# A change to a kernel

A Trainium2 kernel in raw Bass. Each change is traced through the code before it is run; then its result is given, and at the end why.

## The inputs

From the reference program:

~~~python
kernel_name = 'mk_hybrid_d1_jaxref_r8_f5af06'
~~~

The reference program's inputs, by name, type and shape:

~~~text
L0_attn_a_x: float32 [8, 512, 128]
L0_attn_a_norm_w: float32 [128]
L0_attn_a_Wq: float32 [128, 128]
L0_attn_a_Wk: float32 [128, 128]
L0_attn_a_Wv: float32 [128, 128]
L0_attn_a_Wqf: float32 [8, 16]
L0_attn_a_Wkf: float32 [8, 16]
L0_attn_a_Wout: float32 [256, 128]
L0_attn_b_xk: float32 [4, 128, 128]
L0_attn_b_xv: float32 [4, 128, 128]
L0_attn_b_time_decay: float32 [128, 1]
L0_attn_b_time_first: float32 [128, 1]
L0_attn_b_time_mix_k: float32 [1, 1, 128]
L0_attn_b_time_mix_v: float32 [1, 1, 128]
L0_attn_b_time_mix_r: float32 [1, 1, 128]
L0_attn_b_Wk: float32 [128, 128]
L0_attn_b_Wv: float32 [128, 128]
L0_attn_b_Wr: float32 [128, 128]
L0_attn_b_Wo: float32 [128, 128]
L0_ffn_router_w: float32 [128, 8]
L0_ffn_router_b: float32 [8]
L0_ffn_w1: float32 [8, 128, 1024]
L0_ffn_w2: float32 [8, 512, 128]
~~~

## The kernel

This version passes the check below. Parts that the changes do not touch are left out, as marked.

~~~python
import concourse.bass as bass
from concourse import mybir
from contextlib import ExitStack
import itertools
F32 = mybir.dt.float32
BF16 = mybir.dt.bfloat16
I32 = mybir.dt.int32
U32 = mybir.dt.uint32
ALU = mybir.AluOpType
ACT = mybir.ActivationFunctionType
AX = mybir.AxisListType
P = 128
B = 8
T = 512
TPB = T // P
NT = B * TPB
# ... lines 17 to 26 left out
E = 8
# ... lines 28 to 37 left out
Q_COPIES = [(0, slice(0, 3)), (1, slice(3, 5)), (2, slice(5, 6))]
K_COPIES = [(0, slice(0, 4, 3)), (0, slice(5, 6)), (1, slice(1, 5, 3)), (2, slice(2, 3))]
class Chain:
    def __init__(self, engine, sem):
        self.engine, self.sem, self.base, self.n = engine, sem, 0, 0
    def at(self, base):
        self.base, self.n = base, 0
    def link(self, ins):
        self.n += 1
        ins.then_inc(self.sem, 1)
        self.engine.wait_ge(self.sem, self.base + self.n)
LN = 4
LNT = NT // LN
# ... lines 51 to 58 left out
def build(nc, x_in, norm_w, Wq, Wk, Wv, Wqf, Wkf, Wout, xk_in, xv_in, time_decay, time_first,
# ... lines 60 to 64 left out
    with ExitStack() as ctx:
        def sb(name, shape, dt=F32):
            return ctx.enter_context(nc.sbuf_tensor(name, shape, dt))
        X = sb("X", [P, NT, P])
# ... lines 69 to 71 left out
        rstd = sb("rstd", [P, NT])
        stats = sb("stats", [P, NT, 6])
        half = sb("half", [P, NT])
        router = Router(nc, ctx, router_w, router_b)
# ... lines 76 to 79 left out
        spent = build_attention(nc, x_tiles, norm_w, Wq, Wk, Wv, Wqf, Wkf, Wout, X, ident, identb, mv, rstd, stats, half,
                                router, weights, xn_dram["ffn1"])
        xn = sb("xn", [P, NT, P + 1])
        mixing = Mixing(nc, ctx, time_decay, time_first, (mix_k, mix_v, mix_r), (Wk_b, Wv_b, Wr_b, Wo_b))
        build_route(nc, "ffn1", X, xn, ident, mv, rstd, stats, half, router, tokens, expert,
                    pmax, xn_dram["ffn1"], weights, mixing, spent)
        build_experts(nc, "ffn1", ident, weights.w1s, weights.w2s, expert, tokens, xn_dram["ffn1"], x2_dram,
                      (X, x2_dram, xn, ident, mv, rstd, stats, half, mixing))
        build_route(nc, "ffn2", X, xn, ident, mv, rstd, stats, half, router, tokens, expert,
                    pmax, xn_dram["ffn2"])
        build_experts(nc, "ffn2", ident, weights.w1s, weights.w2s, expert, tokens, xn_dram["ffn2"], out_rows)
class Router:
    def __init__(self, nc, ctx, router_w, router_b):
        def sb(n, shape):
            return ctx.enter_context(nc.sbuf_tensor(f"router_{n}", shape, F32))
        self.rw, self.rb, self.logit = sb("rw", [P, E]), sb("rb", [P, E]), sb("logit", [P, NT, E])
        self.loaded = ctx.enter_context(nc.semaphore("router_loaded"))
        self.rows = [ctx.enter_context(nc.semaphore(f"token_rows{u}")) for u in range(2)]
        self.router_w, self.router_b = router_w, router_b
    def load(self, sp):
        sp.dma_start(self.rw[:], self.router_w).then_inc(self.loaded, 16)
        sp.dma_start(self.rb[:], self.router_b.partition_broadcast(P)).then_inc(self.loaded, 16)
class ExpertWeights:
    def __init__(self, nc, ctx, w1, w2):
# ... lines 104 to 107 left out
        self.loaded = ctx.enter_context(nc.semaphore("weights_loaded"))
        self.w1, self.w2 = w1, w2
    def load(self, sp):
        for e in range(E):
            sp.dma_start(self.w1s[:, e, :, :].rearrange("p a n -> p (a n)"), self.w1[e]).then_inc(self.loaded, 16)
            sp.dma_start(self.w2s[:, e, :, :], self.w2[e].rearrange("(k p) n -> p k n", p=P)).then_inc(self.loaded, 16)
class Mixing:
    def __init__(self, nc, ctx, time_decay, time_first, mixes, weights):
        def sb(n, shape):
            return ctx.enter_context(nc.sbuf_tensor(f"rwkv_{n}", shape, F32))
        self.raw, self.mix = sb("wraw", [P, 4, P]), sb("mix", [P, 3])
        self.td, self.tf = sb("td", [P, 1]), sb("tf", [P, 1])
        self.loaded = ctx.enter_context(nc.semaphore("rwkv_loaded"))
        self.decay, self.first, self.mixes, self.weights = time_decay, time_first, mixes, weights
    def load(self, sp):
        for k, w in enumerate(self.weights):
            sp.dma_start(self.raw[:, k, :], w).then_inc(self.loaded, 16)
        for k, m in enumerate(self.mixes):
            sp.dma_start(self.mix[:, k:k + 1], m.rearrange("a b c -> c (a b)")).then_inc(self.loaded, 16)
        sp.dma_start(self.td[:], self.decay).then_inc(self.loaded, 16)
        sp.dma_start(self.tf[:], self.first).then_inc(self.loaded, 16)
# ... lines 129 to 131 left out
def plan():
# ... lines 133 to 142 left out
    def both_banks(kind, b):
        jobs.append((kind, b, 0, 0, 4))
    def bankless(kind, b):
        jobs.append((kind, b, 0, 0, 0))
    for b in range(B):
        behind, after, ahead = b > 0, b + 1 < B, b + 2 < B
        for n in range(UNITS):
            jobs.append(("unit", b, n, 0, 0))
            if b == 0 and 3 <= n < 7:
                jobs.append(("max", 0, 2 * n - 6, 0, 4))
            jobs.append(("unit", b, n, 1, 2))
            if b == 0 and 3 <= n < 7:
                jobs.append(("max", 0, 2 * n - 5, 0, 4))
            if n == 0 and behind:
                extra("negmax", b, 0)
            if n == 0 and ahead:
                extra("turn", b + 2, 0)
            if n in (1, 3) and behind:
                for half in range(2):
                    extra("norm", b - 1, n - 1 + half)
            if n == (2 if behind else 1) and ahead:
                extra("proj", b + 2, 0)
                extra("proj", b + 2, 1)
# ... lines 166 to 173 stand in the diff
            if n == 7 and behind:
# ... lines 175 to 184 stand in the diff
                extra("back", b, 0)
            if (b, n) == (0, 12):
                extra("wturn", 0, 0)
            if (b, n) == (0, 13):
                extra("wlogit", 0, 0)
            if n >= 8 and after:
                jobs.append(("max", b + 1, n - 8, 0, 4))
    jobs += [("norm", B - 1, 2, 0, 4), ("norm", B - 1, 3, 0, 5), ("back", B - 1, 1, 0, 0), ("out", B - 1, 0, 0, 2)]
    bankless("stat", B - 1)
    bankless("xn", B - 1)
    return jobs
def build_attention(nc, x_tiles, norm_w, Wq, Wk, Wv, Wqf, Wkf, Wout, X, ident, identb, mv, rstd, stats, half,
                    router, weights, rows_dram):
    LIN = [[(0, 0)], [(1, 0)], [(2, 0), (3, 2 * P)]]
    NL = 4 * len(LIN)
    NU = NL + 4
    RP = 4
    LAG = 3
    SUM = 16
    RESIDUAL_AT = (2, 5, 8, 10)
    AWAKE = 44
    GROUPS = [(0, 4), (4, 8), (8, 16), (16, 24), (24, 32)]
    group_of = [next(g for g, (lo, hi) in enumerate(GROUPS) if b * TPB < hi) for b in range(B)]
# ... lines 208 to 211 left out
    with ExitStack() as ctx:
        def sb(name, shape, dt=F32):
            return ctx.enter_context(nc.sbuf_tensor(name, shape, dt))
# ... lines 215 to 219 left out
        sc = ctx.enter_context(nc.psum_tensor("scores", [P, 6, T], F32))
# ... lines 221 to 238 left out
        nm = sb("nm", [NP * NW, 2, PARTS, P], BF16)
        nr = sb("nr", [NP * NW, P])
        sums_sb = sb("sums_sb", [P, 2, 2, T])
        den, rden = sb("den", [P, 2, TPB * H // 2]), sb("rden", [P, 2, TPB * H // 2])
        ytok = sb("ytok", [P, 2, TPB, P])
        yT = sb("yT", [P, 2, T])
        wo = sb("wo", [P, 2, P + E])
        wq, wk, wv = sb("wq", [P, P]), sb("wk", [P, P]), sb("wv", [P, P + E])
        nw = sb("nw", [P, 1])
        wqfT, wkfT = sb("wqfT", [FEAT, HD]), sb("wkfT", [FEAT, HD])
        qrep, krep = sb("qrep", [FEAT, HD, H]), sb("krep", [FEAT, HD, H])
        wqp, wkp = sb("wqp", [P, P]), sb("wkp", [P, P])
        wkpT, wk2 = sb("wkpT", [P, P]), sb("wk2", [P, P])
        same = sb("same", [P, H])
        one = sb("one", [P, 1])
        feat = sb("feat", [P, P])
        t1, hs = sb("t1", [P, NT]), sb("hs", [P, NT])
# ... lines 256 to 262 stand in the diff
        pch, vch = sem("pool_steps"), sem("dve_steps")
        stat_s, scale_s, resid_s = sem("stats_done"), sem("scales_done"), sem("residual_ready")
        weights_s, feat_s, wkpT_s, wk2_s = sem("weights_ready_q"), sem("feat_done"), sem("wkpT_ready"), sem("wk2_ready")
        feat_ps, wkpT_ps, wk2_ps = sem("feat_psum"), sem("wkpT_psum"), sem("wk2_psum")
        hn_s, hnT_s, hT_s = sem("hn_ready"), sem("hnT_psum"), sem("hT_ready")
        proj_s, v_s = sem("proj_psum"), sem("v_psum")
        part1_s, rest_s, parts_s = sem("first_part"), sem("rest_ready"), sem("parts_ready")
        vready, vmoved = sem("v_spread"), sem("v_moved")
        stored, q_loaded, k_loaded, k2_loaded = (both(n) for n in ("parts_stored", "q_loaded", "k_loaded", "k2_loaded"))
        k_stored, q_first, k2_first = both("k_parts_stored"), sem("q_first_heads"), sem("k2_first_heads")
        nm_stored, nm_loaded = both("negmax_stored"), both("negmax_loaded")
        masked_s = sem("lin_masked")
        mjob, tjob, ujob, njob, bjob, ojob = (sem(n) for n in (
            "max_scores", "negmax_transposed", "unit_scores", "sums_transposed", "y_transposed", "out_ready"))
        maxed, split_s, exped, normed, backed, added = (sem(n) for n in (
            "max_done", "negmax_split", "weights_ready", "normalised", "yT_ready", "out_added"))
        pv_s, copied = sem("unit_summed"), sem("sums_copied")
        pe_go, sp_go = sem("pe_goes"), sem("sp_goes")
        rmean_ps, rwc_s, woT_ps, woT_s, wlogit_ps, wlogit_s = (sem(n) for n in (
            "router_mean_psum", "router_centred", "wout_turned", "woutT_ready", "wout_router_psum", "wout_router_ready"))
        rstat_s, rscale_s, rcopy_s, rxn_s, raw_s = (sem(n) for n in (
# ... lines 284 to 288 left out
        def quarters(bank):
            return wide(bank).rearrange("p (t c) -> p t c", c=2 * P)
# ... lines 291 to 294 left out
        def masks(b, n):
            return 2 * (b * NL + n) + 2
# ... lines 297 to 299 left out
        def _(sp):
            def load_x(g):
                lo, hi = GROUPS[g]
                sp.dma_start(X[:, lo:hi, :], x_tiles[:, lo:hi, :]).then_inc(x_in_s[g], 16)
            def store(b, n, copied_in):
                u = b % 2
                copies_of = K_COPIES if n else Q_COPIES
                for part, ms in copies_of:
                    if part == 0 and ms == copies_of[0][1]:
                        sp.wait_ge(part1_s, 3 * b + n + 1)
                    if part == 1:
                        sp.wait_ge(parts_s, 3 * b + n + 1)
                    to = parts_dram[n, b, ms].rearrange("m r t -> r m t")
                    sp.dma_start(to, parts[:, u, n, part].unsqueeze(1).broadcast_to([P, to.shape[1], T])).then_inc(copied_in[u], 16)
# ... lines 314 to 317 left out
            def load_heads(n, lo, dst, loaded):
                src = parts_dram[n, 0].rearrange("m (d x g h) t -> x (m d) g (h t)", x=2, g=2, h=NP // 2)
                for hh in range(2):
                    rows = slice(hh * HALF, hh * HALF + ROWS)
                    sp.dma_start(dst[rows].rearrange("r (g h) t -> r g (h t)", g=2)[:, :, T * lo:T * (lo + 2)],
                                 src[hh][:, :, T * lo:T * (lo + 2)]).then_inc(loaded, 16)
            def load(b, n, dst, loaded):
                src = parts_dram[n, b].rearrange("m (d x h) t -> x (m d) (h t)", x=2, h=NP)
                for hh in range(2):
                    rows = slice(hh * HALF, hh * HALF + ROWS)
                    sp.dma_start(dst(rows), src[hh]).then_inc(loaded[b % 2], 16)
                    if b >= 2:
                        sp.wait_ge(loaded[b % 2], LOADED * (b // 2) + 16 * hh + 16)
            def load_q(b):
                u = b % 2
                load(b, 0, lambda rows: qs[u][rows, :, :].rearrange("r h t -> r (h t)"), q_loaded)
            def load_k(b):
                u = b % 2
                load(b, 2, lambda rows: ks[u][rows, WIN:], k_loaded)
            def load_k2(b):
                u = b % 2
                load(b, 1, lambda rows: k2s[u][rows, :, :].rearrange("r h t -> r (h t)"), k2_loaded)
# ... lines 340 to 342 left out
                sp.dma_start(negmax_dram[b], nm[:, u].rearrange("k c q -> k (c q)")).then_inc(nm_stored[u], 16)
                sp.wait_ge(nm_stored[u], 16 * (b // 2 + 1))
                rows = negmax_dram[b].rearrange("(h k) (c f q) -> h f c k q", h=2, f=2, q=WIN)
                for hh in range(2):
                    lo = HALF * hh + ROWS
                    for f in range(2):
                        sp.dma_start(qs[u][lo:lo + PARTS, :, :].rearrange("c m (w f q) -> c f (m w) q", f=2, q=WIN)[:, f],
                                     rows[hh, f]).then_inc(nm_loaded[u], 16)
            def store_rows(b):
                sp.wait_ge(rxn_s, b + 1)
                sp.wait_ge(rcopy_s, b + 1)
                sp.dma_start(rows_dram.rearrange("(p t) d -> p t d", p=P)[:, b * TPB:b * TPB + TPB, :],
                             rows[:, b % 2]).then_inc(router.rows[b % 2], 16)
            load_x(0)
            for dst, src in ((wq, Wq), (wk, Wk), (wv, Wv)):
                sp.dma_start(dst[:, 0:P], src).then_inc(w_in_s, 16)
            sp.dma_start(nw[:], norm_w.rearrange("(p a) -> p a", a=1)).then_inc(w_in_s, 16)
# ... lines 360 to 368 stand in the diff
                    sp.dma_start(wo[lo:lo + SUM, :, 0:P], Wout.rearrange("(k g y r) n -> g y r k n", k=2, g=4, y=2)[g, y])\
                        .then_inc(wo_s, 16)
            store(0, 0, stored)
            store(0, 1, stored)
            sp.wait_ge(stored[0], SPLIT)
            load_heads(1, 0, k2s[0], k2_first)
            load_heads(0, 0, qs[0], q_first)
            store(0, 2, k_stored)
            sp.wait_ge(k2_first, LOADED)
            sp.wait_ge(q_first, LOADED)
            sp.wait_ge(k_stored[0], SPLIT_K)
            sp.wait_ge(pads_s, 1)
            load_k(0)
            sp.wait_ge(k_loaded[0], LOADED)
            load_heads(0, 2, qs[0], q_loaded[0])
            sp.wait_ge(q_loaded[0], LOADED)
            load_heads(1, 2, k2s[0], k2_loaded[0])
            sp.wait_ge(k2_loaded[0], LOADED)
            store_all(1)
            sp.wait_ge(stored[1], SPLIT)
            sp.wait_ge(k_stored[1], SPLIT_K)
            load_q(1)
            sp.wait_ge(pads_s, 2)
            load_k(1)
            negmax(0)
            load_k2(1)
            for b in range(B):
                if b:
                    negmax(b)
                if b + 2 < B:
                    store_all(b + 2)
                    sp.wait_ge(stored[b % 2], SPLIT * (b // 2 + 2))
# ... lines 401 to 419 stand in the diff
            def scales(g):
                part = slice(*GROUPS[g])
                pool.wait_ge(stat_s, g + 1)
                ch.link(nc.gpsimd.tensor_scalar(t1[:, part], mv[:, part, 1], 1.0 + EPS_RMS, EPS_RMS * EPS_LN, ALU.mult, ALU.add))
                nc.gpsimd.tensor_tensor(hs[:, part], t1[:, part], half[:, part], ALU.pow).then_inc(scale_s, 1)
            nc.gpsimd.memset(one[:], 1.0).then_inc(one_s, 1)
            nc.gpsimd.memset(half[:], -0.5)
            nc.gpsimd.memset(mean[:], 1.0 / P)
            ch.link(nc.gpsimd.memset(same[:], 0.0))
            ch.link(nc.gpsimd.memset(ident[:], 0.0))
            nc.gpsimd.affine_select(out=ident[:], in_=ident[:], compare_op=ALU.not_equal, fill=1.0,
                                    base=0, pattern=[[-1, P]], channel_multiplier=1)
            for d in range(HD):
                ch.link(nc.gpsimd.affine_select(out=same[:], in_=same[:], compare_op=ALU.not_equal, fill=0.5,
                                                base=-H * d, pattern=[[-1, H]], channel_multiplier=1))
            ch.link(nc.gpsimd.tensor_copy(identb[:], ident[:]))
            nc.gpsimd.memset(hT[:, :, 0:WIN], 0.0).then_inc(const_s, 1)
# ... lines 437 to 440 left out
                                     [:, :, s, SUM * s + HD:SUM * s + HD + 1], 1.0).then_inc(vpad_s[u], 1)
            scales(0)
            scales(1)
            scales(2)
            pad_values(0)
            ch.link(nc.gpsimd.memset(maskq[:], 0.0))
            for lo in (0, WIN):
                m = maskq[lo:lo + WIN, :, :]
                ch.link(nc.gpsimd.affine_select(out=m, in_=m, compare_op=ALU.is_ge, fill=NEG, base=0,
                                                pattern=[[0, NW], [1, P]], channel_multiplier=-1))
                ch.link(nc.gpsimd.affine_select(out=m, in_=m, compare_op=ALU.is_ge, fill=NEG, base=WIN,
                                                pattern=[[0, NW], [-1, P]], channel_multiplier=1))
            nc.gpsimd.memset(maskq[:, 0, 0:WIN], NEG).then_inc(maskq_s, 1)
            nc.gpsimd.memset(rows[:, :, :, P], 0.0).then_inc(column_s, 1)
            pad_values(1)
            for kind, b, n, a, slot in jobs:
                if kind == "v":
# ... lines 458 to 464 stand in the diff
                        ch.link(nc.gpsimd.tensor_copy(values(u, 0, s)[WIN:], values(u, 1, s)[0:WIN]))
                        ch.link(nc.gpsimd.tensor_copy(values(u, 0, s)[0:WIN, 1:], values(u, 1, s)[WIN:, 0:TPB - 1]))
                    pool.sem_inc(vmoved, 1)
                if kind == "unit" and n < NL:
                    pool.wait_ge(exped, scores_read(b, n, a))
                    for kc, col in LIN[n % len(LIN)]:
                        m = prob[:, n % RP, a, :].rearrange("p (h n) -> p h n", h=2)[:, :, col:col + P]
                        sel = nc.gpsimd.affine_select(out=m, in_=m, compare_op=ALU.is_ge, fill=0.0, base=0,
                                                      pattern=[[0, 2], [1, P]], channel_multiplier=-1)
                    sel.then_inc(masked_s, 1)
                if (kind, b, a) == ("unit", 0, 1) and n in (4, 7):
                    scales(3 if n == 4 else 4)
                if (kind, b, a) == ("unit", 0, 1) and n in RESIDUAL_AT:
                    part = slice(8 * RESIDUAL_AT.index(n), 8 * RESIDUAL_AT.index(n) + 8)
                    ch.link(nc.gpsimd.tensor_scalar(rstd[:, part], mv[:, part, 1], EPS_LN, None, ALU.add))
                    ch.link(nc.gpsimd.tensor_tensor(rstd[:, part], rstd[:, part], half[:, part], ALU.pow))
                    ch.link(nc.gpsimd.tensor_scalar(shift[:, part], mv[:, part, 0], -1.0, None, ALU.mult))
                    ch.link(nc.gpsimd.tensor_tensor(shift[:, part], shift[:, part], rstd[:, part], ALU.mult))
                    ch.link(nc.gpsimd.tensor_scalar(gain[:, part], rstd[:, part], 1.0, None, ALU.add))
                    ch.link(nc.gpsimd.tensor_tensor(unscale[:, part], t1[:, part], hs[:, part], ALU.mult))
                    ch.link(nc.gpsimd.tensor_tensor(unscale[:, part], unscale[:, part], gain[:, part], ALU.mult))
                if kind == "stat":
                    part = slice(b * TPB, b * TPB + TPB)
                    pool.wait_ge(rstat_s, b + 1)
                    ch.link(nc.gpsimd.tensor_scalar(rstd[:, part], mv[:, part, 1], EPS_LN, None, ALU.add))
                    nc.gpsimd.tensor_tensor(rstd[:, part], rstd[:, part], half[:, part], ALU.pow).then_inc(rscale_s, 1)
                    if b >= 2:
                        pool.wait_ge(router.rows[b % 2], 16 * (b // 2))
                    nc.gpsimd.tensor_copy(rows[:, b % 2, :, P + 1:], X[:, part, :]).then_inc(rcopy_s, 1)
                if (kind, n, a) == ("unit", NL, 0):
                    pool.wait_ge(hn_s, b + 1)
                    for t in range(b * TPB, b * TPB + TPB):
                        r = nc.gpsimd.tensor_scalar(X[:, t, :], X[:, t, :], gain[:, t:t + 1], shift[:, t:t + 1],
                                                    ALU.mult, ALU.add)
                    r.then_inc(resid_s, 1)
        @block.scalar
        def _(act):
            act.wait_ge(one_s, 1)
            for u in range(2):
                nc.scalar.activation(ks[u][:], one[:].broadcast_to([P, WIN + NP * T]), ACT.Copy).then_inc(pads_s, 1)
            for kind, b, n, a, slot in jobs:
# ... lines 506 to 524 left out
                if kind == "v":
# ... lines 526 to 529 left out
                    for s in range(2):
                        nc.scalar.activation(values(u, 1, s), quarters(slot)[:, :, 0:P].rearrange("p t (h s d) -> p s t h d", s=2, d=HD)[:, s],
                                             ACT.Copy).then_inc(vready, 1)
                    nc.scalar.activation(hr[:, b * TPB:b * TPB + TPB, :], quarters(slot)[:, :, P:P + E], ACT.Copy).then_inc(vready, 1)
# ... lines 534 to 553 left out
        def _(dve):
            V = nc.vector
            ch = Chain(dve, vch)
            def statistics(g):
                lo, hi = GROUPS[g]
                dve.wait_ge(x_in_s[g], 16)
                for t in range(lo, hi):
                    st = V.bn_stats(stats[:, t, :], X[:, t, :])
# ... lines 562 to 565 left out
            def tokens_in(b):
# ... lines 567 to 569 left out
                for t in range(TPB):
                    k = b * TPB + t
                    h = V.tensor_scalar(hn[:, b % 2, t, :], X[:, k, :], mv[:, k, 0:1], hs[:, k:k + 1], ALU.subtract,
                                        ALU.mult)
# ... lines 574 to 584 left out
            for dst, w in ((wqp, wq), (wkp, wk)):
                V.tensor_scalar(dst[:].rearrange("p (d h) -> p h d", h=H), w[:].rearrange("p (h d) -> p h d", d=HD),
                                nw[:], None, ALU.mult)
            V.tensor_scalar(wv[:, 0:P], wv[:, 0:P], nw[:], None, ALU.mult)
            V.tensor_copy(qrep[:], wqfT[:].unsqueeze(2).broadcast_to([FEAT, HD, H]))
            V.tensor_copy(krep[:], wkfT[:].unsqueeze(2).broadcast_to([FEAT, HD, H])).then_inc(weights_s, 1)
            statistics(1)
            for kind, b, n, a, slot in jobs:
                u = b % 2
                ps = sc[:, slot, :]
                if kind == "feat":
                    dve.wait_ge(const_s, 1)
                    dve.wait_ge(feat_ps, 1)
                    V.tensor_tensor(feat[:].rearrange("p (d h) -> p d h", h=H), ps[:, 0:P].rearrange("p (d h) -> p d h", h=H),
                                    same[:].unsqueeze(1).broadcast_to([P, HD, H]), ALU.mult).then_inc(feat_s, 1)
# ... lines 600 to 612 left out
                    statistics(3)
                if (kind, b, n) == ("proj", 1, 2):
                    statistics(4)
                if kind == "negmax":
                    dve.wait_ge(tjob, b + 1)
                    tr = ps[0:NP * NW, 0:P]
                    ch.link(V.tensor_copy(nm[:, u, 0, :], tr))
                    ch.link(V.tensor_tensor(nr[:], tr, nm[:, u, 0, :], ALU.subtract))
                    ch.link(V.tensor_copy(nm[:, u, 1, :], nr[:]))
                    V.tensor_tensor(nm[:, u, 2, :], nr[:], nm[:, u, 1, :], ALU.subtract).then_inc(split_s, 1)
                if kind == "norm":
                    dve.wait_ge(njob, 4 * b + n + 1)
                    s = ps.rearrange("p (h r) -> p h r", r=SUM)
                    g, half_t = n % 2, TPB // 2
                    ch.link(V.tensor_scalar(den[:, g], s[:, :, HD], EPS_LIN if n < 2 else 0.0, None, ALU.add))
                    ch.link(V.reciprocal(rden[:, g], den[:, g]))
                    V.tensor_tensor(ytok[:, n // 2, half_t * g:half_t * g + half_t].rearrange("p t (h d) -> p (t h) d", d=HD),
# ... lines 630 to 643 stand in the diff
                        st = V.bn_stats(stats[:, t, :], X[:, t, :])
                    ch.link(st)
                    for t in range(b * TPB, b * TPB + TPB):
                        agg = V.bn_aggr(mv[:, t, :], stats[:, t, :])
                    agg.then_inc(rstat_s, 1)
                if kind == "xn":
                    part = slice(b * TPB, b * TPB + TPB)
                    dve.wait_ge(rscale_s, b + 1)
                    dve.wait_ge(router.loaded, 32)
# ... lines 653 to 660 stand in the diff
                        k = b * TPB + t
                        h = V.tensor_scalar(rows[:, u, t, 0:P], X[:, k, :], mv[:, k, 0:1], rstd[:, k:k + 1], ALU.subtract, ALU.mult)
                    h.then_inc(rxn_s, 1)
                if kind == "rmean":
                    dve.wait_ge(rmean_ps, 1)
                    dve.wait_ge(router.loaded, 32)
                    V.tensor_tensor(wv[:, P:], router.rw[:], ps[:, 0:E], ALU.subtract).then_inc(rwc_s, 1)
                if kind == "wlogit":
                    dve.wait_ge(wlogit_ps, 1)
                    V.tensor_copy(wo[:, :, P:], ps[:, 0:2 * E].rearrange("p (k e) -> p k e", k=2)).then_inc(wlogit_s, 1)
                if kind == "max":
                    dve.wait_ge(mjob, b * NP + n + 1)
                    V.tensor_reduce(mx[:, u, :, n, :], sc[:, slot:slot + 2, :].rearrange("p h (w k) -> p h w k", k=P), AX.X, ALU.max,
                                    negate=True).then_inc(maxed, 1)
                if kind == "unit" and a == 1:
                    if unit_no(b, n) in copy_at:
                        copy_sums(*copy_at[unit_no(b, n)])
# ... lines 678 to 683 left out
        def _(pe):
# ... lines 685 to 690 left out
            def half_of(hh):
                return slice(HALF * hh, HALF * hh + HALF)
            def lin_scores(u, j, part, a, slot):
                p = j + 4 * a
                for kc, col in LIN[part]:
                    for hh in range(2):
                        rows = slice(HALF * hh, HALF * hh + ROWS)
# ... lines 698 to 700 left out
            def win_scores(u, j, a, slot):
                p = j + 4 * a
                for f, n in ((0, 1), (1, NW - 1)):
                    for hh in range(2):
                        eye = identb[half_of(hh), half_of(hh)].unsqueeze(1).broadcast_to([HALF, n, WIN])
                        nc.tensor.matmul(sc[:, slot + hh, WIN * f:WIN * (f + n)], maskq[half_of(hh), f, :], eye,
                                         start=f == 0, stop=False, skip_group_check=True)
                for w in range(NW):
                    for hh in range(2):
                        rows = slice(HALF * hh, HALF * hh + ROWS + PARTS)
# ... lines 711 to 714 left out
            def max_scores(u, m, slot):
# ... lines 716 to 720 left out
                for wq in range(NW // 2):
                    for hh, f in tiles:
                        rows = slice(HALF * hh, HALF * hh + ROWS)
# ... lines 724 to 745 left out
            def unit_sums(b, n):
# ... lines 747 to 753 left out
                if n < NL:
                    pe.wait_ge(masked_s, masks(b, n))
# ... lines 756 to 758 left out
            for kind, b, n, a, slot in jobs:
# ... lines 760 to 787 left out
                if kind == "v":
# ... lines 789 to 791 left out
                    for t in range(TPB):
                        mm = nc.tensor.matmul(quarters(slot)[:, t, 0:P + E], hT[:, u, WIN + P * t:WIN + P * t + P], wv[:],
                                              start=True, stop=True)
                    mm.then_inc(v_s, 1)
                if kind == "rmean":
                    take(slot, 1, rwc_s, 1)
                    pe.wait_ge(const_s, 1)
                    pe.wait_ge(router.loaded, 32)
                    nc.tensor.matmul(sc[:, slot, 0:E], mean[:], router.rw[:], start=True, stop=True).then_inc(rmean_ps, 1)
# ... lines 801 to 812 left out
                if kind == "unit":
                    if (b, n, a) == (0, 0, 0):
                        pe.wait_ge(const_s, 1)
                        for k in range(AWAKE):
                            nc.tensor.matmul(acc[:, k % 2, :], identb[:], identb[:].unsqueeze(1).broadcast_to([P, TPB, P]),
# ... lines 818 to 874 left out
                if kind == "out":
                    take(slot, 2, raw_s, b + 1)
# ... lines 877 to 880 left out
                    for t in range(TPB):
                        for k in range(2):
                            mm = nc.tensor.matmul(quarters(slot)[:, t, 0:P + E], yT[:, k, P * t:P * t + P], wo[:, k, :],
                                                  start=k == 0, stop=k == 1)
                    mm.then_inc(ojob, 1)
    return spent
def normalise_tokens(nc, dve, ch, X, xn, stats, mv, rstd, stat_s, scale_s, xn_s, ready=None):
    for q in range(LN + 1):
        if q < LN:
            if ready:
                ready(q)
            part_stats(nc, ch, X, stats, mv, q).then_inc(stat_s, 1)
        if q:
            dve.wait_ge(scale_s, q)
            for t in range(LNT * (q - 1), LNT * q):
                k = nc.vector.tensor_scalar(xn[:, t, 0:P], X[:, t, :], mv[:, t, 0:1], rstd[:, t:t + 1],
                                            ALU.subtract, ALU.mult)
                if t % TPB == TPB - 1:
                    k.then_inc(xn_s, 1)
def norm_scale(nc, pool, ch, mv, rstd, half, q, stat_s, scale_s):
    part = slice(LNT * q, LNT * q + LNT)
    pool.wait_ge(stat_s, q + 1)
    ch.link(nc.gpsimd.tensor_scalar(rstd[:, part], mv[:, part, 1], EPS_LN, None, ALU.add))
    nc.gpsimd.tensor_tensor(rstd[:, part], rstd[:, part], half[:, part], ALU.pow).then_inc(scale_s, 1)
def build_route(nc, name, X, xn, ident, mv, rstd, stats, half, router, tokens, expert,
# ... lines 906 to 908 left out
    with ExitStack() as ctx:
        def sb(n, shape, dt=F32):
            return ctx.enter_context(nc.sbuf_tensor(f"{name}_{n}", shape, dt))
        def sem(n):
            return ctx.enter_context(nc.semaphore(f"{name}_{n}"))
# ... lines 914 to 919 left out
        rw, rb, logit = router.rw, router.rb, router.logit
# ... lines 921 to 924 left out
        before, oneb = sb("before", [P, P], BF16), sb("oneb", [P, P], BF16)
# ... lines 926 to 929 left out
        over, slot, column = sb("over", [P, E], I32), sb("slot", [P, NT], I32), sb("column", [P, NT], I32)
# ... lines 931 to 937 left out
        part = sb("part", [P, 1])
# ... lines 939 to 949 left out
        def _(sp):
            row = xn_dram.rearrange("(p t) d -> p t d", p=P)
            if scored:
                mixing.load(sp)
                for u in range(2):
                    sp.wait_ge(router.rows[u], 16 * (B // 2))
                sp.wait_ge(pmax_s, 1)
                with nc.allow_non_contiguous_dma("one number to a row"):
                    sp.dma_start(row[:, :, P:P + 1], pmax[:].unsqueeze(2)).then_inc(xn_out, 16)
                sp.wait_ge(weights.loaded, 32 * E)
                sp.wait_ge(xn_out, 16)
            else:
                for q in range(LN):
                    sp.dma_start(row[:, LNT * q:LNT * q + LNT, P + 1:], X[:, LNT * q:LNT * q + LNT, :]).then_inc(x_out, 16)
                sp.wait_ge(pmax_s, 1)
                for q in range(LN):
                    sp.dma_start(row[:, LNT * q:LNT * q + LNT, 0:P + 1], xn[:, LNT * q:LNT * q + LNT, :]).then_inc(xn_out, 16)
# ... lines 967 to 969 left out
        def _(pool):
# ... lines 971 to 980 left out
            for dst, step, base, mul in ((columns, 1, 0, 0), (lanes, 1, 0, 0), (part, 1, 0, 1),
# ... lines 982 to 986 left out
            else:
                for q in range(LN):
                    norm_scale(nc, pool, ch, mv, rstd, half, q, stat_s, scale_s)
        @block.scalar
        def _(act):
# ... lines 992 to 1000 left out
            nc.scalar.activation(intile[:, :, 1, :], intile[:, :, 2, :], ACT.Copy, scale=part[:]).then_inc(lane_s, 1)
        @block.tensor
        def _(pe):
            for b in range(0 if scored else B + 1):
                if b < B:
# ... lines 1006 to 1008 left out
                    for t in range(TPB):
                        tr = nc.tensor.transpose(trp[:, b % 2, P * t:P * t + P], xn[:, TPB * b + t, 0:P], ident[:])
# ... lines 1011 to 1030 left out
        def _(dve):
# ... lines 1032 to 1035 left out
            if not scored:
                normalise_tokens(nc, dve, ch, X, xn, stats, mv, rstd, stat_s, scale_s, xn_s)
                dve.wait_ge(logit_s, B)
                ch.link(V.tensor_tensor(logit[:], logit_ps[:], rb[:].unsqueeze(1).broadcast_to(wide), ALU.add))
            ch.link(V.tensor_reduce(best[:], logit[:], AX.X, ALU.max))
            top = best[:].unsqueeze(2).broadcast_to(wide)
            V.tensor_tensor(ex[:], logit[:], top, ALU.subtract).then_inc(shift_s, 1)
            ch.link(V.tensor_tensor(eq[:], logit[:], top, ALU.is_equal))
            dve.wait_ge(const_s, 1)
            ch.link(V.tensor_tensor(cand[:], eq[:], weight[:].unsqueeze(1).broadcast_to(wide), ALU.mult))
            ch.link(V.tensor_reduce(first[:], cand[:], AX.X, ALU.max))
            V.tensor_tensor(hotb[:].rearrange("p e t -> p t e"), cand[:], first[:].unsqueeze(2).broadcast_to(wide),
                            ALU.is_equal).then_inc(hot_s, 1)
            dve.wait_ge(exp_s, 1)
            ch.link(V.tensor_reduce(total[:], ex[:], AX.X, ALU.add))
            if scored:
                V.reciprocal(pmax[:], total[:]).then_inc(pmax_s, 1)
            else:
                ch.link(V.reciprocal(pmax[:], total[:]))
                V.tensor_copy(xn[:, :, P], pmax[:]).then_inc(pmax_s, 1)
# ... lines 1056 to 1058 left out
            ch.link(V.tensor_reduce(count[:], everyone.rearrange("p (e t) -> p e t", e=E), AX.X, ALU.add))
            V.tensor_tensor_scan(cum[:, 1:], ones[:], everyone, 0.0, ALU.mult, ALU.add)
            ch.link(V.tensor_scalar(over[:], count[:], float(P - 1), None, ALU.add))
            ch.link(V.tensor_scalar(over[:], over[:], -P, None, ALU.bitwise_and))
            ch.link(V.tensor_copy(tiles[:], over[:]))
            ch.link(V.tensor_tensor_scan(end[:], ones[:, 0:E], tiles[:], 0.0, ALU.mult, ALU.add))
# ... lines 1065 to 1067 left out
            ch.link(V.tensor_tensor(place[:], before_e, off[:].unsqueeze(2).broadcast_to([P, E, NT]), ALU.add))
            ch.link(V.tensor_tensor(place[:].rearrange("p e t -> p (e t)"), cnt_ps[:, 0, 0:E * NT],
                                    place[:].rearrange("p e t -> p (e t)"), ALU.add))
            ch.link(V.tensor_tensor(place[:], place[:], hotb[:], ALU.mult))
            ch.link(V.tensor_reduce(slotf[:], place[:].rearrange("p e t -> p t e"), AX.X, ALU.add))
# ... lines 1073 to 1076 left out
            V.tensor_tensor(intile[:, :, 2, :], columnb[:].unsqueeze(2).broadcast_to(marks),
                            columns[:].unsqueeze(1).broadcast_to(marks), ALU.is_equal).then_inc(tile_s, 1)
# ... lines 1079 to 1081 left out
            V.tensor_tensor(intile[:, :, 0, :], intile[:, :, 2, :], columns[:, 0:NT].unsqueeze(2).broadcast_to(marks),
                            ALU.mult).then_inc(lane_s, 1)
            for lo in range(0, NT, HALVES):
                V.tensor_tensor(atlane[:, lo:lo + HALVES, :], lanes[:].unsqueeze(1).broadcast_to([P, HALVES, P]),
                                lane[:, lo:lo + HALVES].unsqueeze(2).broadcast_to([P, HALVES, P]), ALU.is_equal)\
                    .then_inc(tile_s, 1)
            dve.wait_ge(pch, 2)
            ch.link(V.tensor_tensor(ended[:], slotno[:].unsqueeze(2).broadcast_to([1, SLOTS, E]),
                                    end[0:1, :].unsqueeze(1).broadcast_to([1, SLOTS, E]), ALU.is_ge))
            ch.link(V.tensor_reduce(past[:], ended[:], AX.X, ALU.add))
# ... lines 1092 to 1095 left out
            ch.link(V.scalar_tensor_tensor(back[:], found[:, 2, :], -1.0, spare[:], ALU.add, ALU.mult))
            V.scalar_tensor_tensor(tokens[:, :, 0], found[:, 1, :], float(NT), found[:, 0, :], ALU.mult, ALU.add)
            ch.link(V.tensor_tensor(low[:], found[:, 1, :], back[:], ALU.subtract))
            V.scalar_tensor_tensor(tokens[:, :, 1], found[:, 0, :], float(P), low[:], ALU.mult, ALU.add)
def build_experts(nc, name, ident, w1s, w2s, expert, tokens, xn_dram, rows_out, recurrence=None):
    R = 8
    Q = 4
    AHEAD = 5
    with ExitStack() as ctx:
        def sb(n, shape, dt=F32):
            return ctx.enter_context(nc.sbuf_tensor(f"{name}_{n}", shape, dt))
# ... lines 1107 to 1128 left out
        def _(pool):
            def load(s):
                nc.gpsimd.indirect_dma_start(
                    out=xt[:, s % R, :], out_offset=None, in_=xn_dram,
                    in_offset=bass.IndirectOffsetOnAxis(ap=tokens[:, s, 0:1], axis=0)).then_inc(loaded[s % R], 16)
            for s in range(AHEAD):
                load(s)
            for s in range(SLOTS):
                if s + AHEAD < SLOTS:
                    load(s + AHEAD)
# ... lines 1139 to 1179 left out
        def _(dve):
            def scaled(v):
# ... lines 1182 to 1184 left out
                nc.vector.scalar_tensor_tensor(yo[:, v % R, :], y_ps[:, v % 2, 0:P], xt[:, v % R, P:P + 1],
                                               xt[:, v % R, P + 1:], ALU.mult, ALU.add).then_inc(yo_s, 1)
# ... lines 1187 to 1199 left out
            for s in range(SLOTS):
# ... lines 1201 to 1209 left out
                nc.vector.tensor_tensor(hgT[:, s % Q].rearrange("p k n -> p (k n)"), up[:, s % 2, 1, :], sa[:, s % Q, :],
                                        ALU.mult).then_inc(hg_s, 1)
# ... lines 1212 to 1265 left out
class Recurrence:
    def __init__(self, nc, ctx, stage_sem, banks, sa, hgT, w1c, X, x2_dram, xn, ident, mv, rstd, stats, half, mixing):
        def sb(n, shape, dt=F32):
            return ctx.enter_context(nc.sbuf_tensor(f"rwkv_{n}", shape, dt))
# ... lines 1270 to 1274 left out
        wraw, mix, td, tf, w_in = mixing.raw, mixing.mix, mixing.td, mixing.tf, mixing.loaded
# ... lines 1276 to 1293 left out
        k_s, v_s, r_s, kmin_s, kc_s, er_s, er1_s, kv_s, fkc_s, fkv_s, sk_s, sv_s, num_s, dr_s, rd_s, o_s, out_s, add_s = (
            sem(n) for n in ("k_psum", "v_psum", "r_psum", "k_clamped", "k_exp", "r_exp", "r_exp_plus_one", "kv_ready",
                             "first_k", "first_kv", "k_scanned", "kv_scanned", "numerator", "denominator", "reciprocal", "o_ready", "out_psum", "added"))
        pch, vch, ach, lam_s, eps_s = (sem(n) for n in ("pool_steps", "dve_steps", "act_steps", "lam_ready", "eps_ready"))
        pe_go = sem("pe_goes")
        def tiles(b):
            return slice(TPB * b, TPB * b + TPB)
        def sync(sp):
            for b in range(B):
                sp.dma_start(X[:, tiles(b), :],
                             x2_dram[T * b:T * b + T, :].rearrange("(t p) d -> p t d", p=P)).then_inc(got[b], 16)
        def gpsimd(pool):
            ch = Chain(pool, pch)
            nc.gpsimd.memset(eps[:], EPS_RWKV).then_inc(eps_s, 1)
            def scales(b):
                pool.wait_ge(stat_s, b + 1)
                ch.link(nc.gpsimd.tensor_scalar(rstd[:, tiles(b)], mv[:, tiles(b), 1], EPS_LN, None, ALU.add))
                ch.link(nc.gpsimd.tensor_tensor(rstd[:, tiles(b)], rstd[:, tiles(b)], half[:, tiles(b)], ALU.pow))
                ch.link(nc.gpsimd.tensor_tensor(shift[:, tiles(b)], mv[:, tiles(b), 0], rstd[:, tiles(b)], ALU.mult))
                nc.gpsimd.tensor_scalar(shift[:, tiles(b)], shift[:, tiles(b)], -1.0, None, ALU.mult).then_inc(scale_s, 1)
            def output(b):
# ... lines 1315 to 1318 left out
                nc.gpsimd.tensor_tensor(o[:, b % 2, :], num[:, b % 2, :], rd[:, b % 2, :], ALU.mult).then_inc(o_s, 1)
            for b in range(LEAD + 1):
                scales(b)
            for b in range(B):
# ... lines 1323 to 1325 left out
                ch.link(nc.gpsimd.tensor_tensor(dn[:, u, :], fkc[:, u, :], sk[:, u, 0:T], ALU.add))
# ... lines 1327 to 1329 left out
                nc.gpsimd.tensor_tensor(dr[:, u, :], dn[:, u, :], er1[:, u, :], ALU.mult).then_inc(dr_s, 1)
# ... lines 1331 to 1334 left out
                nc.gpsimd.tensor_tensor(num[:, u, :], fkv[:, u, :], sv[:, u, 0:T], ALU.add).then_inc(num_s, 1)
# ... lines 1336 to 1346 left out
        def scalar(act):
            def tokens_in(b):
                act.wait_ge(scale_s, b + 1)
                for t in range(TPB * b, TPB * b + TPB):
                    n = nc.scalar.activation(xn[:, t, 0:P], X[:, t, :], ACT.Identity, scale=rstd[:, t:t + 1],
# ... lines 1352 to 1356 left out
            def result(b):
                act.wait_ge(out_s, b + 1)
                nc.scalar.activation(X[:, tiles(b), :].rearrange("p t d -> p (t d)"), out_ps[:], ACT.Copy).then_inc(add_s, 1)
# ... lines 1360 to 1402 left out
        def tensor(pe):
            def turn(b):
# ... lines 1405 to 1407 left out
                for t in range(TPB):
                    tr = nc.tensor.transpose(turn_ps[:, P * t:P * t + P], xn[:, TPB * b + t, 0:P], ident[:])
# ... lines 1410 to 1416 left out
            def out(b):
# ... lines 1418 to 1420 left out
                nc.tensor.matmul(out_ps[:], ident[:], X[:, tiles(b), :].rearrange("p t d -> p (t d)"), start=True,
# ... lines 1422 to 1441 left out
        def prepare_vector(dve):
# ... lines 1443 to 1449 left out
            ch.link(V.tensor_scalar(old[:], mix[:], -1.0, 1.0, ALU.mult, ALU.add))
            dve.wait_ge(tr_s, 1)
            ch.link(V.tensor_copy(wT[:].rearrange("p k n -> p (k n)"), wT_ps))
            for k in range(3):
                V.tensor_scalar(wcur[:, k, :], wT[:, k, :], mix[:, k:k + 1], None, ALU.mult)
                w = V.tensor_scalar(wold[:, k, :], wT[:, k, :], old[:, k:k + 1], None, ALU.mult)
            w.then_inc(w_s, 1)
            dve.wait_ge(lam_s, 2)
            ch.link(V.tensor_scalar(lamw[:], lamw[:], lam[:], None, ALU.mult))
        def vector(dve):
# ... lines 1460 to 1462 left out
            def statistics(b):
                dve.wait_ge(got[b], 16)
                for t in range(TPB * b, TPB * b + TPB):
                    st = V.bn_stats(stats[:, t, :], X[:, t, :])
# ... lines 1467 to 1481 left out
            for b in range(B):
# ... lines 1483 to 1487 left out
                V.tensor_tensor(ps[:, u, 1, :], ps[:, u, 1, :], kc[:, u, :], ALU.mult).then_inc(kv_s, 1)
                V.tensor_tensor_scan(sk[:, u, 1:], lamw[:], kc[:, u, :], 0.0, ALU.mult, ALU.add).then_inc(sk_s, 1)
                dve.wait_ge(kv_s, b + 1)
                V.tensor_tensor_scan(sv[:, u, 1:], lamw[:], ps[:, u, 1, :], 0.0, ALU.mult, ALU.add).then_inc(sv_s, 1)
# ... lines 1492 to 1516 left out
~~~

## The check

Each version is built for the chip and then run in the instruction-level simulator with its race detector on. The run must end, and the outputs must be finite and agree with the reference within bounds. A version can fail by a data race, a semaphore race, a deadlock, NaN or inf, wrong values, a read of memory that it has not written, or a refusal by the build. The simulator fills memory that was never written with NaN and refuses most reads of bytes that still belong to an earlier tile.

## Change 1, to the kernel above

~~~diff
--- before.py
+++ after.py
@@ -166,8 +166,8 @@
             if n == (4 if behind else 2):
                 if ahead:
                     extra("proj", b + 2, 2)
-                if after:
-                    both_banks("v", b + 1)
+            if n == (6 if behind else 2) and after:
+                both_banks("v", b + 1)
             if n == 5 and behind:
                 extra("back", b - 1, 0)
                 extra("back", b - 1, 1)
@@ -175,10 +175,12 @@
                 both_banks("out", b - 1)
             if n == 7 and not behind:
                 extra("negmax", 0, 0)
-            if n == 8 and behind:
-                bankless("stat", b - 1)
-            if n == 10 and behind:
-                bankless("xn", b - 1)
+            if not after and (n < 6 or n == 8):
+                bankless("stat", min(n, B - 2))
+            if not after and 1 <= n < 6:
+                bankless("xn", n - 1)
+            if not after and n in (9, 10):
+                bankless("xn", n - 4)
             if n == UNITS - 1 and not after:
                 extra("norm", b, 0)
                 extra("norm", b, 1)
@@ -256,7 +258,7 @@
         gain, shift = sb("gain", [P, NT]), sb("shift", [P, NT])
         unscale = sb("unscale", [P, NT])
         mean = sb("mean", [P, P])
-        hr, raw = sb("hr", [P, NT, E]), sb("raw", [P, 2, TPB, E])
+        hr = sb("hr", [P, NT, E])
         rows = sb("rows", [P, 2, TPB, ROW])
         x_in_s, w_in_s, wo_s = [sem(f"x_loaded{g}") for g in range(len(GROUPS))], sem("w_loaded"), sem("wout_loaded")
         const_s, one_s, pads_s, vpad_s, maskq_s = sem("consts"), sem("one_ready"), sem("pads_ready"), both("vpad_zeroed"), sem("maskq_ready")
@@ -360,9 +362,10 @@
             with nc.allow_non_contiguous_dma("128 numbers"):
                 sp.dma_start(wqfT[:], Wqf.rearrange("d f -> f d")).then_inc(w_in_s, 16)
                 sp.dma_start(wkfT[:], Wkf.rearrange("d f -> f d")).then_inc(w_in_s, 16)
-            for g in range(1, len(GROUPS)):
+            load_x(1)
+            router.load(sp)
+            for g in range(2, len(GROUPS)):
                 load_x(g)
-            router.load(sp)
             for y in range(2):
                 for g in range(4):
                     lo = 64 * y + SUM * g
@@ -401,19 +404,17 @@
                     sp.wait_ge(k_stored[b % 2], SPLIT_K * (b // 2 + 2))
                     sp.wait_ge(exped, scores_read(b, NL - 1, 1))
                     load_k2(b + 2)
-                    if b:
-                        store_rows(b - 1)
                     sp.wait_ge(exped, scores_read(b, NU - 1, 1))
                     load_q(b + 2)
                     load_k(b + 2)
-                elif b + 1 < B:
-                    store_rows(b - 1)
+            for b in range(5):
+                store_rows(b)
             sp.wait_ge(exped, scores_read(B - 2, NU - 1, 1))
             sp.wait_ge(pv_s, unit_no(B - 2, NU - 1) + 1)
             sp.wait_ge(parts_s, 3 * B)
             weights.load(sp)
-            store_rows(B - 2)
-            store_rows(B - 1)
+            for b in range(5, B):
+                store_rows(b)
         @block.gpsimd
         def _(pool):
             ch = Chain(pool, pch)
@@ -458,7 +459,7 @@
                     u = b % 2
                     pool.wait_ge(vready, 3 * b + 3)
                     if b:
-                        pool.wait_ge(masked_s, masks(b - 1, 2 if b == 1 else 4))
+                        pool.wait_ge(masked_s, masks(b - 1, 2 if b == 1 else 6))
                     else:
                         pool.wait_ge(vpad_s[1], 2)
                     for s in range(2):
@@ -630,14 +631,14 @@
                                     s[:, :, 0:HD], rden[:, g].unsqueeze(2).broadcast_to([P, half_t * H, HD]),
                                     ALU.mult).then_inc(normed, 1)
                 if kind == "out":
-                    dve.wait_ge(ojob, b + 1)
+                    part = slice(b * TPB, b * TPB + TPB)
                     dve.wait_ge(resid_s, b + 1)
-                    part = slice(b * TPB, b * TPB + TPB)
                     dve.wait_ge(vready, 3 * b + 3)
-                    V.tensor_tensor(X[:, part, :], quarters(slot)[:, :, 0:P], X[:, part, :], ALU.add).then_inc(added, 1)
                     ch.link(V.tensor_tensor(hr[:, part, :], hr[:, part, :], unscale[:, part].unsqueeze(2).broadcast_to([P, TPB, E]),
                                             ALU.mult))
-                    V.tensor_tensor(raw[:, u], quarters(slot)[:, :, P:P + E], hr[:, part, :], ALU.add).then_inc(raw_s, 1)
+                    dve.wait_ge(ojob, b + 1)
+                    V.tensor_tensor(X[:, part, :], quarters(slot)[:, :, 0:P], X[:, part, :], ALU.add).then_inc(added, 1)
+                    V.tensor_tensor(router.logit[:, part, :], quarters(slot)[:, :, P:P + E], hr[:, part, :], ALU.add).then_inc(raw_s, 1)
                 if kind == "stat":
                     dve.wait_ge(added, b + 1)
                     for t in range(b * TPB, b * TPB + TPB):
@@ -653,8 +654,9 @@
                     dve.wait_ge(raw_s, b + 1)
                     if b == 0:
                         dve.wait_ge(column_s, 1)
-                    ch.link(V.tensor_tensor(raw[:, u], raw[:, u], rstd[:, part].unsqueeze(2).broadcast_to([P, TPB, E]), ALU.mult))
-                    V.tensor_tensor(router.logit[:, part, :], raw[:, u], router.rb[:].unsqueeze(1).broadcast_to([P, TPB, E]), ALU.add)
+                    scores = router.logit[:, part, :]
+                    ch.link(V.tensor_tensor(scores, scores, rstd[:, part].unsqueeze(2).broadcast_to([P, TPB, E]), ALU.mult))
+                    V.tensor_tensor(scores, scores, router.rb[:].unsqueeze(1).broadcast_to([P, TPB, E]), ALU.add)
                     if b >= 2:
                         dve.wait_ge(router.rows[u], 16 * (b // 2))
                     for t in range(TPB):
~~~

### Trace

1. The hunks in order.
- plan(), first hunk: `v` for b+1 goes from n=4 to n=6 when b>0 and stays at n=2 for b=0. It uses slots 4 and 5.
- plan(), second hunk: `stat`/`xn` for 0..6 all move into the last batch.
- Buffers: `raw` [P,2,TPB,E] is gone.
- SP setup: `router.load` is issued after `load_x(1)`.
- SP loop: `store_rows` leaves it. 0..4 precede `weights.load`, and 5..7 follow it.
- Pool `v`: the wait becomes `masks(b - 1, 6)` for b>=2.
- DVE `out`: the `hr` multiply precedes the `ojob` wait, and scores go into `router.logit`.
- DVE `xn`: it scales and adds bias in place in `router.logit`.

2. New job order at b=7, with B=8.
- n=0: stat 0.
- n=1: stat 1, xn 0.
- n=2: stat 2, xn 1.
- n=3: stat 3, xn 2.
- n=4: stat 4, xn 3.
- n=5: stat 5, xn 4.
- n=8: `min(8, 6)` = stat 6.
- n=9: xn 5. n=10: xn 6.
- Tail: stat 7, xn 7.

Each index 0..7 occurs once per kind, in rising order, so counting waits such as `dve.wait_ge(rscale_s, b + 1)` keep their meaning. Stat 6 needs `added` at 7. The `both_banks("out", b - 1)` line under `if n == 7 and behind` puts out 6 at n=7, ahead of n=8. Out 0..5 belong to earlier batches.

3. Can the two-deep `rows` buffer deadlock? Pool stat b waits for `router.rows[b % 2]` at 16*(b//2), and DVE xn b waits for the same value.
- Stat 2 needs rows[0]>=16, which is store 0. That needs `rxn_s`>=1 and `rcopy_s`>=1, hence xn 0 (n=1) and stat 0 (n=0), both earlier than n=2.
- Stat 3 needs store 1, fed by xn 1 at n=2.
- Stat 4 needs rows[0]>=32, store 2, fed by xn 2 at n=3.
- Stat 5 needs rows[1]>=32, store 3, fed by xn 3 at n=4.
- Stat 6 needs rows[0]>=48, store 4, fed by xn 4 at n=5. Store 4 is the last one in `range(5)`, so it is issued before SP turns to the weights.
- Stat 7 needs rows[1]>=48, store 5, fed by xn 5 at n=9.

No wait refers to a store whose producer comes later on the engine that waits.

4. Does SP reach store 0 in time? Its loop first runs `negmax(7)`, which depends on the DVE `negmax` job of b=7. In plan() that `extra("negmax", b, 0)` precedes stat 0 within n=0, so DVE does it without the row stores. For b<=5 SP waits on `exped` at `scores_read(b, NU - 1, 1)`, batches that end before batch 7. Between store 4 and store 5 stand waits on `exped` and `pv_s` for batch 6 and `parts_s` 24, none of which depends on row stores. The leading lines of `negmax` are left out but unchanged. The cycle is absent on the printed lines.

5. Could two stores share one semaphore while in flight? The Trainium skill's DMA page warns that a second DMA's partial increments can satisfy a wait meant for the first. Stores 0 and 2 share rows[0]. Store 2 waits for `rcopy_s`>=3 and `rxn_s`>=3, and stat 2 and xn 2 each waited for rows[0]>=16 first. So store 0 has posted its full 16 before store 2 issues. Stores 3/5 and 4/6 behave likewise. The final `sp.wait_ge(router.rows[u], 16 * (B // 2))` asks for 64 and four stores supply 64. The same waits order the overwriting of `rows`: pool's copy into P+1.. and DVE's writes to 0..P both follow the earlier DMA.

6. Does pool or DVE block the attention pipeline at b=7? DVE xn 0 waits for `rscale_s`>=1 from pool stat 0. Pool gets there after the masks of unit (7,0), which need `exped`, from ACT and PE. ACT and PE need no result of xn. Pool stat 2 waits for SP, and SP waits only for xn 0 and stat 0, already done or able to proceed. Progress holds through the last trip.

7. Moved `v`. NL = 4*3 = 12. For b>=2, `masks(b - 1, 6)` = 2*(12(b-1)+6)+2 = 24(b-1)+14. Pool's own increments when it meets this job are 24(b-1) from full batches plus 7 units times 2 halves, 24(b-1)+14. The value is exactly attainable and no later mask is required. For b=1 the job is at n=2 of batch 0 and the value is 6, three units. Both agree.

8. Is moved `v` still early enough and safe on its buffers? v(b+1) reads `hT` of parity (b+1)%2. The turn that rewrites this parity is b+3, at n=0 of outer b+1, after n=6 of outer b. Units of b+1 follow v. The values buffer of that parity was last read by units of b-1, further in the past than before. `hr` for b+1 is read in out(b+1), in outer b+2, behind `vready` 3b+6. In PSUM, v at n=6 lies between `back` at n=5 and `out` at n=7. PE's `take` guards by job order; its body is left out but is not changed.

9. DVE `out`. The `hr` multiply reads ACT's `hr` after `vready` 3b+3, and `unscale` after `resid_s` b+1. Pool links the `unscale` operations in batch 0 at n=2..10, before the n=12 residual job. `ch.link` waits for the multiply, so the later logit add reads finished bytes. The X add and the logit add both follow `ojob`. `raw_s` sits on the second and last PSUM reader. The Trainium skill calls the VectorE queue strict FIFO, and PE's `take(slot, 2, raw_s, b + 1)` again keys on the final read. Each add has one PSUM input and one SBUF input, which is legal.

10. Who writes `router.logit` before `xn` reads it? The `out` add writes slice 4b..4b+3, and xn b waits for `raw_s` b+1. The in-place multiply is linked before the in-place bias add. Shapes are [P,4,8] throughout, and slices of different b are disjoint, so even out 6 at n=7, between xn 4 and xn 5, touches nothing pending. The first foreign reader is in the next block. Every printed use of `raw` in the tensor sense is replaced; SBUF shrinks by 256 bytes.

11. Moved `router.load`. Its two DMAs supply 32 on their own semaphore, and every printed reader waits for 32. X groups have separate semaphores. Going earlier breaks no count.

12. Delayed `stat`/`xn`: could X, `mv` or `rstd` of a batch be rewritten meanwhile? X(b) gets its residual at unit (b,12) and its add in out(b), both earlier. `mv` and `rstd` for batch 0..6 get their first-pass values in batches 0 and 1, so nothing comes between. Stat follows `added`, and `rstat_s` and `rscale_s` hand the slices on.

13. Forecast: the version should pass. The riskiest new access is the reuse of `rows[:, b % 2]` in consecutive units with SP storing alongside. It is closed by `pool.wait_ge(router.rows[b % 2], 16 * (b // 2))` and its DVE twin, whose stores needed in these units, 0..4, all precede the weights. What remains uncertain is in the omitted lines of `extra`, `take` and `negmax`.

Verdict before the run: it passes the check (chance of passing: 86 in 100).

### Result

The version passed the check.

## Why change 1 passed

A near version failed with a data race:

~~~text
RaceCondition: Serialization hazard (Pool instruction with Q7 core 4 writing SBUF partitions 64-79 then Pool instruction with Q7 core 0 writing SBUF partitions 64-79): the earlier instruction is Pool instruction #134 and engine Pool is only synchronized with Pool instructions through #128 when the current instruction issues; two Q7 cores both reading, or both writing, the same 16 SBUF partitions at the same time can corrupt data and hang the Pool engine (seen on trn2 hardware). Make the Pool engine wait for the earlier instruction's completion before it issues the current one.
Earlier instruction:
[cut]
~~~

From that version to this one:

~~~diff
--- before.py
+++ after.py
@@ -460,5 +460,5 @@
                     pool.wait_ge(vready, 3 * b + 3)
                     if b:
-                        pool.wait_ge(masked_s, masks(b - 1, 2 if b == 1 else 4))
+                        pool.wait_ge(masked_s, masks(b - 1, 2 if b == 1 else 6))
                     else:
                         pool.wait_ge(vpad_s[1], 2)
~~~

The place most easily broken is the Pool `v` job. Its copies such as `tensor_copy(values(u, 0, s)[WIN:], ...)` start in the upper partitions, likely 64 (WIN's value is not printed), so Q7 core 0 writes 64-79. The masks before it, `affine_select` over all partitions of `prob`, use core 4 there. Pool's program order does not separate the cores, so the copy must wait for every earlier mask to complete.

With `v` moved to n=6, the last masks are those of unit 6, and `masks(b - 1, 6)` = 24(b-1)+14 is exactly the number of increments issued. The near version kept 4, which is 24(b-1)+10. It leaves units 5 and 6 open: unit 5 has two selects per half (4), unit 6 one per half (2), six instructions. The message says the same: synchronized through #128, earlier instruction #134. That #134 is the last select of unit 6, and the later instruction the first copy, is likely; the message does not name them.

The rule on the two cores comes from the message; that consecutive Pool instructions are no barrier is also in the Trainium skill's GPSIMD page. The `rows` reuse is held by its own waits and store order.

On a chip. No chip run of this version is shown, and a pass in the simulator leaves that open.

The trace in hindsight. The forecast was right, but the trace never named the hazard that the near version met. Step 7 came closest: it recounted 24(b-1)+14 correctly, yet used it only to show that the wait can be met, not what it orders.
Step 13 calls `rows` "the riskiest new access"; the run of the near version puts it at the Pool mask wait.
Step 1, "for 0..6 all move into the last batch": only 0..5 move; stat 6 and xn 6 already stood at n=8 and n=10 there.
Step 11, "every printed reader waits for 32": the `rb` add in `build_route` shows no such wait.
Step 12, "in batches 0 and 1": the `rstd` chain runs only at b=0.
Steps 4, 8 and 13 lean on left-out `negmax`, `take` and `extra`; the pass settles those doubts for the simulator.

To carry over. When a Pool job whose output starts at a higher partition is moved past other Pool work, recount its completion wait so that it covers every full-height Pool write now issued before it, and ask what the wait orders as well as whether it can be met.
